# A change to a kernel

A Trainium2 kernel in Tile for eight cores. Each change is traced through the code before it is run; then its result is given, and at the end why.

## The inputs

The reference program's inputs, by name, type and shape, before any split over the cores:

~~~text
x: bfloat16 [2708, 512]
adj: bfloat16 [2708, 2708]
L0_gnn_W: bfloat16 [512, 512]
L0_gnn_b: bfloat16 [512]
L2_gnn_W_sa: bfloat16 [512, 512]
L2_gnn_a_sa: bfloat16 [1, 1024]
L2_gnn_W_gcnb: bfloat16 [512, 512]
L2_gnn_b_gcnb: bfloat16 [512]
L2_gnn_Wa: bfloat16 [1, 1024]
L2_gnn_ba: bfloat16 [1]
L2_gnn_Wb: bfloat16 [1, 1024]
L2_gnn_bb: bfloat16 [1]
L3_gnn_weight: bfloat16 [512, 512]
~~~

## The kernel

This version passes the check below.

~~~python
import math
from concourse import bass, mybir
from concourse.kernels.custom_comms.operand import DstId, remote_transfer
from concourse.libnrt import PhysicalAddress, get_dma_mask_from_physical, logical_to_physical_core_id
BF = mybir.dt.bfloat16
F16 = mybir.dt.float16
F32 = mybir.dt.float32
A = mybir.AluOpType
AF = mybir.ActivationFunctionType
N = 2708
D = 512
NT = 22
OWN = 339
ROWS = [(0, 128), (128, 128), (256, 83)]
PIECES = [(0, 8), (8, 16), (16, 22)]
E_SHIFT = 64.0
def kt(t):
    return 128 if t < 16 else 112 if t < NT - 1 else 100
def k0(t):
    return 128 * t if t < 16 else 2048 + 112 * (t - 16)
def input_shard_spec():
    return {}
def kernel(tc, ins, outs):
    nc = tc.nc
    x, adj, out = ins["x"], ins["adj"], outs[0]
    groups = [list(range(8))]
    from contextlib import ExitStack
    with ExitStack() as es:
        cpool = es.enter_context(tc.sbuf_pool(name="const", bufs=1))
        wk = es.enter_context(tc.sbuf_pool(name="work", bufs=2))
        pp = es.enter_context(tc.psum_pool(name="ps", bufs=8))
        def const(shape, dt, name):
            return cpool.tile(shape, dt, name=name)
        def bank(dt=F32):
            return pp.tile([128, 512 if dt == F32 else 1024], dt, name="bank", tag="bank")
        yg = cpool.tile([128, NT, D], F16, name="yg", tag="yg")
        x1g = cpool.tile([128, NT, D], F16, name="x1g", tag="x1g")
        x2g = const([128, NT, D], F16, "x2g")
        bag = const([128, NT, D], BF, "bag")
        srg = const([128, NT], F32, "srg")
        ces = ExitStack()
        cc = ces.enter_context(
            tc.collective(
                replica_groups=groups,
                shared_outs=[yg[:], x1g[:], x2g[:], bag[:], srg[:]],
                sems=15,
            )
        )
        sem_i = [0]
        E = mybir.EngineType
        es.enter_context(tc.manual_schedule(engines={E.PE, E.DVE, E.Activation, E.Pool, E.SP}))
        def gather(dst, src, p, width):
            nonlocal cc
            sem = cc.sems[sem_i[0]]
            sem_i[0] += 1
            t0, t1 = PIECES[p]
            q, m = (16, 128) if p < 2 else (14, 84)
            d = dst[: 8 * q, t0:t1, :] if width > 1 else dst[: 8 * q, t0:t1]
            pat = "R (c q) f -> S (q R) c f" if width > 1 else "R (c q) f -> S (q R) (c f)"
            inc = cc.remote_dma_broadcast_einops(d, src[:m], remote_sem=sem, repeat=pat, sizes={"q": q})
            cc.wait_inc(sem, inc, acquire=[d])
        warm = const([128, 1], F32, "warm")
        w0n = cpool.tile([128, 4, D], BF, name="w0n", tag="wn")
        nc.scalar.dma_start(out=w0n[:], in_=ins["L0_gnn_W"][:].rearrange("(t p) f -> p t f", p=128))
        pid = nc.sync.partition_id()
        pid = nc.s_assert_within(nc.sync.snap(pid), 0, 7)
        lrow = nc.s_assert_within(nc.sync.snap(pid - (pid // 4) * 4 + 2704), 2704, 2707)
        av = adj[0:2704, :].rearrange("(m r) f -> r m f", r=8)
        xv = x[0:2704, :].rearrange("(m r) f -> r m f", r=8)
        natall = cpool.tile([128, 3, N], BF, name="natall", tag="nat")
        nat = [natall[:, i, :] for i in range(3)]
        xo = [cpool.tile([128, D], BF, name=f"xo{i}", tag=f"xo{i}") for i in range(3)]
        for i, (o, n) in enumerate(ROWS):
            m = min(n, 338 - o)
            if i < 2:
                nc.sync.dma_start(out=xo[i][:m], in_=xv[bass.ds(pid, 1), o : o + m, :])
            if i == 1:
                nc.sync.dma_start(out=xo[2][:82], in_=xv[bass.ds(pid, 1), 256:338, :])
                nc.sync.dma_start(out=xo[2][82:83], in_=x[bass.ds(lrow, 1), :])
            nc.sync.dma_start(out=nat[i][:m], in_=av[bass.ds(pid, 1), o : o + m, :])
            if m < n:
                nc.sync.dma_start(out=nat[i][m:n], in_=adj[bass.ds(lrow, 1), :])
        b0b = const([128, D], BF, "b0b")
        nc.sync.dma_start(out=b0b[:], in_=ins["L0_gnn_b"][:].unsqueeze(0).broadcast_to([128, D]))
        nc.vector.memset(warm[:], 0.0)
        nc.scalar.activation(warm[:], warm[:], AF.Sqrt)
        identb = const([128, 128], BF, "identb")
        nc.gpsimd.memset(identb[:], 0.0)
        nc.gpsimd.affine_select(
            out=identb[:], in_=identb[:], pattern=[[-1, 128]], compare_op=A.not_equal, fill=1.0, base=0,
            channel_multiplier=1,
        )
        identh = const([128, 128], F16, "identh")
        nc.gpsimd.tensor_copy(identh[:], identb[:])
        onesh = const([128, 128], F16, "onesh")
        nc.vector.memset(onesh[:], 1.0)
        ones16 = const([128, 1], F16, "ones16")
        nc.vector.memset(ones16[:], 16.0)
        eps = const([128, 1], F32, "eps")
        nc.vector.memset(eps[:], 1e-5)
        nhalf = const([128, 1], F32, "nhalf")
        nc.gpsimd.memset(nhalf[:], -0.5)
        nc.vector.memset(srg[:], 0.0)
        adjT = const([128, NT, OWN], BF, "adjT")
        nc.vector.memset(adjT[96:128, 16:22, :], 0.0)
        def last_rows(w, rhs, between):
            o, n = ROWS[2]
            sT = wk.tile([128, 4, 83], F16, name="sT", tag="sT", bufs=1)
            def turn(f):
                nc.tensor.transpose(tr[:n, f * 128 : f * 128 + 128], sT[:, f, :], identh[:])
            for f in range(4):
                av = bank()
                for t in range(NT):
                    k = kt(t)
                    nc.tensor.matmul(
                        av[:, :n], rhs[:k, t, f * 128 : f * 128 + 128], w[:k, t, o : o + n],
                        start=t == 0, stop=t == NT - 1,
                    )
                nc.scalar.copy(sT[:, f, :], av[:, :n])
            between()
            tr = bank(F16)
            for f in range(4):
                turn(f)
            return tr
        def zt():
            return wk.tile([128, D], F32, name="z", tag="z", bufs=4)
        def small(name, w=1):
            return wk.tile([128, w], F32, name=name, tag=name, bufs=4)
        def rpow(dst, src):
            nc.gpsimd.tensor_tensor(dst, src, nhalf[: src.shape[0]], A.pow)
        def w3_half(h):
            pb = bank(BF)
            for k in range(2):
                f = 2 * h + k
                for o in range(4):
                    c = k * 512 + o * 128
                    nc.tensor.transpose(pb[:, c : c + 128], w3n[:, o, f * 128 : f * 128 + 128], identb[:])
            return pb
        pbw = bank()
        for _ in range(7):
            nc.tensor.matmul(
                pbw[:], onesh[:], onesh[:].unsqueeze(1).broadcast_to([128, 4, 128]), start=True, stop=True
            )
        w0t = cpool.tile([128, 4, D], BF, name="w0t", tag="wt")
        incT = const([128, NT, OWN], F16, "incT")
        scr = incT[:, 0:8, :].rearrange("p a b -> p (a b)")[:, 0:N]
        rs3 = const([128, 3], F32, "rs3")
        d3 = const([128, 3], F32, "d3")
        c3 = const([128, 3], F32, "c3")
        nc.vector.memset(c3[:], 1.0)
        nc.vector.memset(rs3[:], 1.0)
        dd = [d3[:, i : i + 1] for i in range(3)]
        ys = [cpool.tile([128, D], F16, name=f"ys{i}", tag=f"ys{i}") for i in range(3)]
        nc.vector.memset(ys[2][64:96], 0.0)
        xT = cpool.tile([128, 4, OWN], BF, name="xT", tag="xT")
        act_copy, dve_copy = nc.scalar.copy, nc.vector.tensor_copy
        def nat_transposes(i, a, b, eng):
            o, n = ROWS[i]
            pb = bank(BF)
            for t in range(a, b):
                k = kt(t)
                c = (t - a) * 128
                nc.tensor.transpose(pb[:k, c : c + n], nat[i][:n, k0(t) : k0(t) + k], identb[:n, :n])
            pv = pb[:].rearrange("p (a b) -> p a b", a=8)
            if b < NT:
                eng(adjT[:, a:b, o : o + n], pv[:, : b - a, :n])
            else:
                eng(adjT[:112, a : b - 1, o : o + n], pv[:112, : b - 1 - a, :n])
                eng(adjT[:100, b - 1, o : o + n], pv[:100, b - 1 - a, :n])
        def count(i):
            n = ROWS[i][1]
            nc.vector.tensor_scalar(scr[:n], nat[i][:n], 0.0, 0.0, A.is_gt, A.add, accum_out=c3[:n, i : i + 1])
        def row_sum(i):
            n = ROWS[i][1]
            nc.vector.tensor_scalar(scr[:n], nat[i][:n], 1.0, 1.0, A.mult, A.add, accum_out=rs3[:n, i : i + 1])
            rpow(dd[i][:n], rs3[:n, i : i + 1])
        def x_transposes(i, eng):
            o, n = ROWS[i]
            pb = bank(BF)
            for f in range(4):
                nc.tensor.transpose(pb[:, f * 128 : f * 128 + n], xo[i][:n, f * 128 : f * 128 + 128], identb[:n, :n])
            eng(xT[:, :, o : o + n], pb[:, 0:512].rearrange("p (a b) -> p a b", a=4)[:, :, 0:n])
        yacc = [None] * 3
        def y_matmul(i):
            o, n = ROWS[i]
            yacc[i] = bank()
            for f in range(4):
                nc.tensor.matmul(yacc[i][:n], xT[:, f, o : o + n], w0t[:, f, :], start=f == 0, stop=f == 3)
        def y_out(i):
            n = ROWS[i][1]
            nc.scalar.activation(ys[i][:n], yacc[i][:n], AF.Identity, scale=dd[i][:n])
            gather(yg, ys[i], i, D)
        for h, eng in ((0, act_copy), (1, dve_copy)):
            pb = bank(BF)
            for k in range(2):
                f = 2 * h + k
                for o in range(4):
                    c = k * 512 + o * 128
                    nc.tensor.transpose(pb[:, c : c + 128], w0n[:, o, f * 128 : f * 128 + 128], identb[:])
            eng(w0t[:, 2 * h : 2 * h + 2, :], pb[:].rearrange("p (a b) -> p a b", a=2))
        x_transposes(0, act_copy)
        y_matmul(0)
        row_sum(0)
        x_transposes(1, act_copy)
        x_transposes(2, act_copy)
        y_out(0)
        nat_transposes(0, 0, 8, act_copy)
        row_sum(1)
        nat_transposes(0, 8, 16, dve_copy)
        y_matmul(1)
        nat_transposes(0, 16, 22, act_copy)
        y_out(1)
        nat_transposes(1, 0, 8, dve_copy)
        y_matmul(2)
        row_sum(2)
        nat_transposes(1, 8, 16, act_copy)
        nat_transposes(1, 16, 22, dve_copy)
        y_out(2)
        acc0 = [bank() for _ in range(2)] + [None]
        def rows_t(acc, w, rhs, i, ts):
            o, n = ROWS[i]
            for t in ts:
                k = kt(t)
                nc.tensor.matmul(acc[:n], w[:k, t, o : o + n], rhs[:k, t, :], start=t == 0, stop=t == NT - 1)
        def part_rows(acc, w, rhs, i, p):
            rows_t(acc, w, rhs, i, range(*PIECES[p]))
        part_rows(acc0[0], adjT, yg, 0, 0)
        nat_transposes(2, 0, 8, act_copy)
        count(0)
        count(1)
        nat_transposes(2, 8, 16, dve_copy)
        nat_transposes(2, 16, 22, act_copy)
        part_rows(acc0[1], adjT, yg, 1, 0)
        junk = const([1, 8], F16, "junk")
        nc.sync.dma_start(out=junk[:], in_=ys[2][0:1, 0:8])
        alb = const([128, 2, D], BF, "alb")
        nc.sync.dma_start(
            out=alb[:],
            in_=ins["L2_gnn_a_sa"][:].rearrange("a (k f) -> a k f", k=2).broadcast_to([128, 2, D]),
        )
        wsa = const([128, 4, D], BF, "wsa")
        nc.sync.dma_start(out=wsa[:], in_=ins["L2_gnn_W_sa"][:].rearrange("(t p) f -> p t f", p=128))
        wg = const([128, 4, D], BF, "wg")
        nc.sync.dma_start(out=wg[:], in_=ins["L2_gnn_W_gcnb"][:].rearrange("(t p) f -> p t f", p=128))
        w3n = cpool.tile([128, 4, D], BF, name="w3n", tag="wn")
        nc.sync.dma_start(out=w3n[:], in_=ins["L3_gnn_weight"][:].rearrange("(t p) f -> p t f", p=128))
        wab1 = const([128, 4, 2], BF, "wab1")
        wab2 = const([128, 2, D], BF, "wab2")
        bab = const([128, 2], BF, "bab")
        bgb = const([128, D], BF, "bgb")
        nc.sync.dma_start(out=bgb[:], in_=ins["L2_gnn_b_gcnb"][:].unsqueeze(0).broadcast_to([128, D]))
        for k, (w, b) in enumerate([("L2_gnn_Wa", "L2_gnn_ba"), ("L2_gnn_Wb", "L2_gnn_bb")]):
            with nc.allow_non_contiguous_dma(reason="small weight column"):
                nc.sync.dma_start(
                    out=wab1[:, :, k], in_=ins[w][0, 0:D].rearrange("(t p) -> p t", p=128)
                )
            nc.sync.dma_start(out=wab2[:, k, :], in_=ins[w][:, D : 2 * D].broadcast_to([128, D]))
            nc.sync.dma_start(out=bab[:, k : k + 1], in_=ins[b][:].unsqueeze(0).broadcast_to([128, 1]))
        def stats(z, n):
            st = small("st", 6)
            mv = small("mv", 2)
            nc.vector.bn_stats(st[:n], z[:n])
            nc.vector.bn_aggr(mv[:n], st[:n])
            return mv
        def std_of(mv, n):
            sd = small("sd")
            nc.scalar.activation(sd[:n], mv[:n, 1:2], AF.Sqrt, bias=eps[:n])
            return sd
        def rstd_of(mv, n):
            ve = small("ve")
            rs = small("rs")
            nc.vector.tensor_scalar(ve[:n], mv[:n, 1:2], 1e-5, None, A.add)
            rpow(rs[:n], ve[:n])
            return rs
        part_rows(acc0[0], adjT, yg, 0, 1)
        rows_t(acc0[0], adjT, yg, 0, range(16, 19))
        h3 = const([128, 3], F32, "h3")
        id3 = const([128, 3], F32, "id3")
        ideg = [id3[:, i : i + 1] for i in range(3)]
        hb = const([128, OWN], F16, "hb")
        pre = [cpool.tile([128, D], F32, name=f"pre{i}", tag=f"pre{i}") for i in range(3)]
        def pre_row(i):
            n = ROWS[i][1]
            nc.gpsimd.tensor_tensor(pre[i][:n], xo[i][:n], b0b[:n], A.add)
        def pre_row2(i):
            n = ROWS[i][1]
            dy = zt()
            nc.scalar.activation(dy[:n], ys[i][:n], AF.Identity, scale=dd[i][:n])
            nc.gpsimd.tensor_tensor(pre[i][:n], pre[i][:n], dy[:n], A.add)
        def inc_mask(a, b):
            s = (slice(None), slice(a, b), slice(None))
            nc.vector.tensor_scalar(incT[s], adjT[s], 0.0, None, A.is_gt)
        def inc_mul(a, b):
            s = (slice(None), slice(a, b), slice(None))
            nc.vector.tensor_tensor(
                incT[s], incT[s], hb[:].unsqueeze(1).broadcast_to([128, b - a, OWN]), A.mult
            )
        def inc_add(a, b, eng=nc.vector):
            s = (slice(None), slice(a, b), slice(None))
            eng.tensor_tensor(incT[s], incT[s], adjT[s], A.add)
        count(2)
        for i in range(3):
            pre_row(i)
        pre_row2(0)
        cm = const([128, 3], F32, "cm")
        nc.vector.tensor_scalar(cm[:], c3[:], 1e-24, None, A.max)
        nc.gpsimd.tensor_tensor(h3[:], cm[:], nhalf[:].broadcast_to([128, 3]), A.pow)
        pre_row2(1)
        pre_row2(2)
        inc_mask(0, 8)
        hc = const([128, 3], F32, "hc")
        nc.vector.tensor_scalar(hc[:], h3[:], 60000.0, None, A.min)
        pbh = bank()
        for i, (o, n) in enumerate(ROWS):
            dg = wk.tile([128, 128], F16, name="dgh", tag="dgh", bufs=8)
            nc.vector.tensor_scalar(dg[:n, :n], identb[:n, :n], hc[:n, i : i + 1], None, A.mult)
            nc.tensor.matmul(pbh[:, o : o + n], onesh[:n, :], dg[:n, :n], start=True, stop=True)
        rows_t(acc0[0], adjT, yg, 0, range(19, 22))
        nc.scalar.copy(hb[:], pbh[:, :OWN])
        inc_mask(8, 22)
        x1 = [cpool.tile([128, D], F16, name=f"x1_{i}", tag=f"x1_{i}") for i in range(3)]
        nc.gpsimd.memset(x1[2][64:96], 0.0)
        vcol = const([128, 4, 2], F32, "vcol")
        vb = const([128, 2, D], F16, "vb")
        def v_product(j):
            k, f = 1 - j // 4, j % 4
            pr = wk.tile([128, D], F32, name="vprod", tag="vprod", bufs=2)
            nc.gpsimd.tensor_tensor(pr[:], wsa[:, f, :], alb[:, k, :], A.mult)
            nc.scalar.activation(pr[:], pr[:], AF.Copy, accum_out=vcol[:, f, k : k + 1])
        def l0_end(i, fill, vs=()):
            n = ROWS[i][1]
            z = zt()
            nc.vector.scalar_tensor_tensor(z[:n], acc0[i][:n, :D], dd[i][:n], pre[i][:n], A.mult, A.add)
            mv = stats(z, n)
            sd = std_of(mv, n)
            for v in vs:
                v_product(v)
            fill()
            rs = small("rs")
            nc.vector.reciprocal(rs[:n], sd[:n])
            nc.vector.tensor_scalar(x1[i][:n], z[:n], mv[:n, 0:1], rs[:n], A.subtract, A.mult)
            gather(x1g, x1[i], i, D)
        inc_mul(0, 4)
        v_product(0)
        l0_end(0, lambda: inc_mul(4, 7), (1, 2))
        inc_mul(7, 8)
        inc_add(0, 4)
        part_rows(acc0[1], adjT, yg, 1, 1)
        part_rows(acc0[1], adjT, yg, 1, 2)
        v_product(3)
        l0_end(1, lambda: inc_add(4, 7), (4, 5))
        inc_add(7, 8)
        inc_mul(8, 16)
        for t in range(12, 16):
            inc_add(t, t + 1, nc.gpsimd)
        acc1 = [bank() for _ in range(2)] + [None]
        acc0[2] = last_rows(adjT, yg, lambda: rows_t(acc1[0], incT, x1g, 0, range(0, 4)))
        rows_t(acc1[0], incT, x1g, 0, range(4, 8))
        part_rows(acc1[1], incT, x1g, 1, 0)
        vdiag = {}
        def v_diag(k):
            for f in range(4):
                dg = wk.tile([128, 128], F16, name="dgh", tag="dgh", bufs=8)
                nc.gpsimd.tensor_tensor(dg[:], identb[:], vcol[:, f, k : k + 1].broadcast_to([128, 128]), A.mult)
                vdiag[k, f] = dg
        l0_end(2, lambda: inc_add(8, 12))
        part_rows(acc1[0], incT, x1g, 0, 1)
        rows_t(acc1[1], incT, x1g, 1, range(8, 12))
        v_product(6)
        v_product(7)
        inc_mul(16, 22)
        inc_add(16, 22)
        v_diag(1)
        v_diag(0)
        dg1 = const([128, 3], F32, "dg1")
        nc.vector.tensor_tensor(dg1[:], c3[:], h3[:], A.mult)
        nc.vector.scalar_tensor_tensor(dg1[:], rs3[:], -1.0, dg1[:], A.add, A.add)
        nc.vector.reciprocal(id3[:], dg1[:])
        scr2 = const([128, D], F16, "scr2")
        x2 = [const([128, D], F16, f"x2_{i}") for i in range(3)]
        sl = [const([128, 1], F32, f"sl{i}") for i in range(3)]
        sr = [const([128, 1], F32, f"sr{i}") for i in range(3)]
        nc.gpsimd.memset(x2[2][64:96], 0.0)
        nc.gpsimd.memset(sr[2][64:96], 0.0)
        slb = const([128, OWN], F16, "slb")
        cl = const([128, 3], F32, "cl")
        nc.gpsimd.memset(cl[:], 1.0)
        xd = [const([128, 2], F32, f"xd{i}") for i in range(3)]
        def dot(i, row, dst):
            n = ROWS[i][1]
            nc.vector.scalar_tensor_tensor(scr2[:n], x2[i][:n], 1.0, row[:n], A.mult, A.mult, accum_out=dst)
        diag = {}
        def sl_slow(i):
            n = ROWS[i][1]
            pr = wk.tile([128, D], F32, name="vprod", tag="vprod", bufs=2)
            nc.gpsimd.tensor_tensor(pr[:n], x2[i][:n], vb[:n, 0, :], A.mult)
            nc.scalar.activation(pr[:n], pr[:n], AF.Copy, accum_out=sl[i][:n])
        def sl_diag(i, eng):
            n = ROWS[i][1]
            dg = wk.tile([128, 128], F16, name="dgs", tag="dgs", bufs=3)
            eng.tensor_tensor(dg[:n, :n], identb[:n, :n], sl[i][:n].broadcast_to([n, n]), A.mult)
            diag[i] = dg
        def sr_dot(i):
            n = ROWS[i][1]
            dot(i, vb[:, 1, :], sr[i][:n])
        def l1_end(i, fill=None):
            n = ROWS[i][1]
            z = zt()
            nc.vector.scalar_tensor_tensor(z[:n], acc1[i][:n, :D], ideg[i][:n], x1[i][:n], A.mult, A.add)
            mv = stats(z, n)
            sd = std_of(mv, n)
            if fill:
                fill()
            rs = small("rs")
            nc.vector.reciprocal(rs[:n], sd[:n])
            nc.vector.tensor_scalar(x2[i][:n], z[:n], mv[:n, 0:1], rs[:n], A.subtract, A.mult)
            gather(x2g, x2[i], i, D)
        def l1_xd(i, k):
            n = ROWS[i][1]
            xdr = small("xdr")
            dot(i, wab2[:, k, :], xdr[:n])
            nc.vector.tensor_scalar(xd[i][:n, k : k + 1], xdr[:n], bab[:n, k : k + 1], 0.5, A.add, A.mult)
        mnz = cpool.tile([128, NT, OWN], F16, name="mnz", tag="nat")
        def mnz_part(a, b):
            nc.vector.tensor_scalar(mnz[:, a:b, :], adjT[:, a:b, :], 0.0, None, A.not_equal)
        mnz_part(0, 22)
        part_rows(acc1[0], incT, x1g, 0, 2)
        rows_t(acc1[1], incT, x1g, 1, range(12, 16))
        for k in (1, 0):
            pb = bank()
            for f in range(4):
                nc.tensor.matmul(pb[:, f * 128 : f * 128 + 128], onesh[:], vdiag[k, f][:], start=True, stop=True)
            nc.scalar.copy(vb[:, k, :], pb[:])
        l1_end(0)
        part_rows(acc1[1], incT, x1g, 1, 2)
        l1_end(1, lambda: sr_dot(0))
        gather(srg, sr[0], 0, 1)
        gacc = [bank() for _ in range(4)]
        GT = cpool.tile([128, 4, OWN], F16, name="GT", tag="GT")
        def g_part(f, p):
            g_t(f, range(*PIECES[p]))
        def g_t(f, ts):
            for t in ts:
                k = kt(t)
                nc.tensor.matmul(
                    gacc[f][:, :OWN], x2g[:k, t, f * 128 : f * 128 + 128], adjT[:k, t, :],
                    start=t == 0, stop=t == NT - 1,
                )
        acc1[2] = last_rows(incT, x1g, lambda: g_t(0, range(0, 3)))
        g_t(0, range(3, 8))
        for f in range(1, 3):
            g_part(f, 0)
        g_t(3, range(0, 4))
        sl_slow(0)
        def fill2():
            sl_slow(1)
            sr_dot(1)
        l1_end(2, fill2)
        dot(2, vb[:, 0, :], sl[2][:83])
        sl_diag(2, nc.vector)
        sl_diag(0, nc.gpsimd)
        sl_diag(1, nc.gpsimd)
        gather(srg, sr[1], 1, 1)
        sr_dot(2)
        gather(srg, sr[2], 2, 1)
        nc.scalar.activation(warm[:], warm[:], AF.Exp)
        pbs = bank()
        def sl_row(i):
            o, n = ROWS[i]
            nc.tensor.matmul(pbs[:, o : o + n], onesh[:n, :], diag[i][:n, :n], start=True, stop=True)
        for i in range(3):
            sl_row(i)
        nc.scalar.copy(slb[:], pbs[:, :OWN])
        g_t(3, range(4, 8))
        eT = incT
        srs = const([128, NT], F32, "srs")
        es2 = const([128, 2, OWN], F32, "es2")
        def e_shift(p):
            a, b = PIECES[p]
            nc.vector.tensor_scalar(srs[:, a:b], srg[:, a:b], -0.01, math.log(E_SHIFT), A.mult, A.add)
        def e_pair(t0):
            k = kt(t0)
            for t in (t0, t0 + 1):
                u = wk.tile([128, OWN], F16, name="u", tag="u", bufs=6)
                nc.vector.tensor_scalar(u[:k], slb[:k], srg[:k, t : t + 1], 0.0, A.add, A.max)
                nc.scalar.activation(eT[:k, t, :], u[:k], AF.Exp, bias=srs[:k, t : t + 1], scale=-0.99)
        def e_mask(t0):
            k = kt(t0)
            s = (slice(0, k), slice(t0, t0 + 2), slice(None))
            nc.vector.tensor_tensor(eT[s], eT[s], mnz[s], A.mult)
            if t0 == 0:
                nc.gpsimd.tensor_copy(es2[:], eT[s])
            else:
                nc.gpsimd.tensor_tensor(es2[:k], es2[:k], eT[s], A.add)
        def gt_out(f):
            nc.vector.tensor_copy(GT[:, f, :], gacc[f][:, :OWN])
        e_shift(0)
        e_pair(0)
        e_pair(2)
        e_mask(0)
        e_pair(4)
        e_mask(2)
        e_pair(6)
        e_mask(4)
        for f in range(4):
            g_part(f, 1)
        e_shift(1)
        e_pair(8)
        e_mask(6)
        e_pair(10)
        e_mask(8)
        e_pair(12)
        e_mask(10)
        e_pair(14)
        for f in range(4):
            g_part(f, 2)
        e_shift(2)
        gt_out(0)
        e_pair(16)
        gt_out(1)
        e_pair(18)
        e_mask(12)
        gt_out(2)
        gt_out(3)
        e_pair(20)
        e_mask(14)
        e_mask(16)
        e_mask(18)
        e_mask(20)
        bwt = cpool.tile([128, 4, D], BF, name="bwt", tag="wt")
        tb = [cpool.tile([128, D], F32, name=f"tb{i}", tag=f"pre{i}") for i in range(3)]
        aa = const([128, 2, 3], F32, "aa")
        ET = cpool.tile([128, 4, OWN], F16, name="ET", tag="xT")
        x3 = [cpool.tile([128, D], F16, name=f"x3_{i}", tag=f"ys{i}") for i in range(3)]
        bas = [cpool.tile([128, D], BF, name=f"bas{i}", tag=f"x1_{i}") for i in range(3)]
        nc.gpsimd.memset(bas[2][64:96], 0.0)
        xb = [None] * 3
        pbb = bank()
        def l2_b(i):
            o, n = ROWS[i]
            xb[i] = bank()
            for f in range(4):
                nc.tensor.matmul(xb[i][:n], GT[:, f, o : o + n], wg[:, f, :], start=f == 0, stop=f == 3)
            for f in range(4):
                nc.tensor.matmul(
                    pbb[:n, 2 * i : 2 * i + 2], GT[:, f, o : o + n], wab1[:, f, :], start=f == 0, stop=f == 3
                )
            nc.scalar.copy(tb[i][:n], xb[i][:n])
        def l2_gates():
            nc.vector.memset(aa[:], 0.0)
            for i in range(3):
                n = ROWS[i][1]
                for k in range(2):
                    nc.scalar.activation(
                        aa[:n, k, i : i + 1], pbb[:n, 2 * i + k : 2 * i + k + 1], AF.Tanh,
                        bias=xd[i][:n, k : k + 1], scale=0.5,
                    )
            nc.vector.tensor_scalar(aa[:], aa[:], 0.5, 0.5, A.mult, A.add)
        def l2_bias():
            for i in range(3):
                n = ROWS[i][1]
                bga = zt()
                nc.scalar.activation(bga[:n], bgb[:n], AF.Identity, scale=aa[:n, 1, i : i + 1])
                nc.vector.scalar_tensor_tensor(tb[i][:n], tb[i][:n], aa[:n, 1, i : i + 1], bga[:n], A.mult, A.add)
        for i in range(3):
            l2_b(i)
        eshb = wk.tile([128, 1024], F16, name="esh", tag="vprod", bufs=2)
        esh = eshb[:, 0 : 2 * OWN].rearrange("p (a b) -> p a b", a=2)
        s3 = const([128, 3], F32, "s3")
        nc.gpsimd.memset(s3[:], 1.0)
        def e_sums():
            esb = bank()
            for i, (o, n) in enumerate(ROWS):
                for h in range(2):
                    nc.tensor.matmul(
                        esb[:n, i : i + 1], esh[:, h, o : o + n], ones16[:], start=h == 0, stop=h == 1
                    )
            nc.vector.tensor_tensor(s3[:, 0:2], esb[:, 0:2], cl[:, 0:2], A.mult)
            nc.vector.tensor_tensor(s3[:83, 2:3], esb[:83, 2:3], cl[:83, 2:3], A.mult)
            nc.vector.tensor_scalar(s3[:], s3[:], 1e-5 * E_SHIFT, None, A.add)
            nc.vector.reciprocal(s3[:], s3[:])
            nc.vector.tensor_tensor(s3[:], s3[:], cl[:], A.mult)
            nc.vector.tensor_tensor(s3[:], s3[:], aa[:, 0, :], A.mult)
        def e_rows(i, hooks):
            o, n = ROWS[i]
            for f in range(4):
                acc = bank()
                for t in range(NT):
                    k = kt(t)
                    nc.tensor.matmul(
                        acc[:, :n], x2g[:k, t, f * 128 : f * 128 + 128], eT[:k, t, o : o + n],
                        start=t == 0, stop=t == NT - 1,
                    )
                nc.scalar.copy(ET[:, f, o : o + n], acc[:, :n])
                hook = hooks.get((i, f))
                if hook:
                    hook()
        vv = [None] * 3
        xa = [None] * 3
        zz = [None] * 3
        def l2_mm(i):
            o, n = ROWS[i]
            xa[i] = bank()
            for f in range(4):
                nc.tensor.matmul(xa[i][:n], ET[:, f, o : o + n], wsa[:, f, :], start=f == 0, stop=f == 3)
        def l2_v(i):
            n = ROWS[i][1]
            vv[i] = zt()
            nc.vector.scalar_tensor_tensor(vv[i][:n], xa[i][:n], s3[:n, i : i + 1], tb[i][:n], A.mult, A.add)
            nc.scalar.activation(vv[i][:n], vv[i][:n], AF.Tanh, scale=0.5)
        def l2_end(i):
            o, n = ROWS[i]
            z = vv[i]
            nc.vector.scalar_tensor_tensor(z[:n], z[:n], 0.5, x2[i][:n], A.mult, A.add)
            mv = stats(z, n)
            nc.vector.tensor_scalar(bas[i][:n], z[:n], mv[:n, 0:1], None, A.is_gt)
            gather(bag, bas[i], i, D)
            zz[i] = (z, mv)
        def l2_norm(i):
            n = ROWS[i][1]
            z, mv = zz[i]
            rs = rstd_of(mv, n)
            nc.vector.tensor_scalar(x3[i][:n], z[:n], mv[:n, 0:1], rs[:n], A.subtract, A.mult)
        def e_first():
            for i in range(3):
                for k in range(2):
                    l1_xd(i, k)
        def e_gates():
            for i in range(3):
                m = ROWS[i][1]
                nc.scalar.activation(cl[:m, i : i + 1], sl[i][:m], AF.Exp, scale=-0.01)
            l2_gates()
            nc.vector.tensor_scalar(esh, es2[:], 0.0625, None, A.mult)
        def e_out(i):
            l2_v(i)
            l2_end(i)
        hooks = {
            (0, 0): e_first, (0, 2): e_gates, (0, 3): l2_bias, (1, 0): e_sums, (1, 1): lambda: e_out(0),
            (2, 0): lambda: e_out(1),
        }
        e_rows(0, hooks)
        l2_mm(0)
        e_rows(1, hooks)
        wtr = [w3_half(0)]
        l2_mm(1)
        e_rows(2, hooks)
        wtr.append(w3_half(1))
        l2_mm(2)
        e_out(2)
        for h in range(2):
            nc.scalar.activation(bwt[:, 2 * h : 2 * h + 2, :], wtr[h][:].rearrange("p (a b) -> p a b", a=2), AF.Sign)
        for i in range(3):
            l2_norm(i)
        nc.scalar.activation(warm[:], warm[:], AF.Sqrt)
        ces.close()
        outa = cpool.tile([128, NT, D], BF, name="outa", tag="yg")
        outb = cpool.tile([128, NT, D], BF, name="outb", tag="x1g")
        nc.vector.memset(outa[:, 0:8, :], 0.0)
        nc.vector.memset(outa[:, 8:16, :], 0.0)
        nc.gpsimd.memset(outb[:, 0:8, :], 0.0)
        og = [outa[:, 0:8, :], outa[:, 8:16, :], outb[:, 0:8, :]]
        cc = es.enter_context(
            tc.collective(replica_groups=groups, shared_outs=[outa[:], outb[:]], sems=3, stream="out")
        )
        def send_rows(i, src):
            n = ROWS[i][1]
            for arm in tc.SwitchCoreId([E.Pool], n=256):
                rank = arm.logical % 8
                base = arm.logical - rank
                phys = [logical_to_physical_core_id(base + r, arm.node_id_4, trn_type="TRN2") for r in range(8)]
                assert phys[rank] == arm.pa.phys
                masks = [get_dma_mask_from_physical(p, phys[0]) for p in phys]
                pa = PhysicalAddress.from_phys(phys[0])
                cc.remote_dma_fused(
                    [
                        remote_transfer(
                            dst_ids=[DstId(rid=pa.rid, pnc=pa.pnc)],
                            dma_engine_mask=masks[rank],
                            remote_sem=cc.sems[i].sem,
                            src=src[:n],
                            dst=og[i][:n, rank, :],
                        )
                    ]
                )
                if rank == 0:
                    cc.wait_inc(cc.sems[i], sum(bin(m).count("1") for m in masks), acquire=[og[i][:n]])
        BT = cpool.tile([128, 4, OWN], F16, name="BT", tag="GT")
        accs = {}
        def l3_part(i, pieces):
            for f in range(4):
                l3_f(i, f, pieces)
        def l3_f(i, f, pieces):
                o, n = ROWS[i]
                if (i, f) not in accs:
                    accs[i, f] = bank()
                acc = accs[i, f]
                for p in pieces:
                    for t in range(*PIECES[p]):
                        k = kt(t)
                        nc.tensor.matmul(
                            acc[:, :n], bag[:k, t, f * 128 : f * 128 + 128], adjT[:k, t, o : o + n],
                            start=t == 0, stop=t == NT - 1,
                        )
                if 2 in pieces:
                    nc.scalar.copy(BT[:, f, o : o + n], acc[:, :n])
        def l3_end(i):
            o, n = ROWS[i]
            z = zt()
            nh = 2 if i == 2 else 1
            w = D // nh
            st = wk.tile([128, 2, 6], F32, name="st2", tag="st2", bufs=2)
            mv = small("mv", 2)
            for h in range(nh):
                ps = bank()
                c = slice(w * h, w * h + w)
                for f in range(4):
                    nc.tensor.matmul(ps[:n, :w], BT[:, f, o : o + n], bwt[:, f, c], start=f == 0, stop=f == 3)
                nc.vector.scalar_tensor_tensor(z[:n, c], ps[:n, :w], 0.0, x3[i][:n, c], A.max, A.add)
                nc.vector.bn_stats(st[:n, h, :], z[:n, c])
            nc.vector.bn_aggr(mv[:n], st[:n, :nh, :])
            sd = std_of(mv, n)
            rs = small("rs")
            nc.vector.reciprocal(rs[:n], sd[:n])
            zo = cpool.tile([128, D], BF, name=f"zo{i}", tag=f"xo{i}")
            nc.vector.tensor_scalar(zo[:n], z[:n], mv[:n, 0:1], rs[:n], A.subtract, A.mult)
            send_rows(i, zo)
            m = min(n, 338 - o)
            nc.sync.dma_start(
                out=out[8 * o : 8 * (o + m), :].rearrange("(p r) f -> p r f", r=8), in_=og[i][:m]
            )
            if m < n:
                nc.scalar.dma_start(out=out[8 * (o + m) : N, :].unsqueeze(0), in_=og[i][m:n, 0:4, :])
        l3_part(0, [0])
        l3_part(0, [1])
        l3_part(1, [0])
        l3_part(0, [2])
        l3_f(1, 0, [1, 2])
        l3_end(0)
        for f in range(1, 4):
            l3_f(1, f, [1, 2])
        l3_f(2, 0, [0, 1])
        l3_end(1)
        l3_f(2, 0, [2])
        for f in range(1, 4):
            l3_f(2, f, [0, 1, 2])
        l3_end(2)
~~~

## The check

Each version is built for the chip and then run in the instruction-level simulator with its race detector on. The run must end, and the outputs must be finite and agree with the reference within bounds. A version can fail by a data race, a semaphore race, a deadlock, NaN or inf, wrong values, a read of memory that it has not written, or a refusal by the build. The simulator fills memory that was never written with NaN and refuses most reads of bytes that still belong to an earlier tile. Tile gives a tile its slot at its first write; tiles of one tag take their slots in the order in which the code first writes them, while other ready work may be reordered; a deadlock over slots is found when the kernel is built. The race detector takes semaphore waits and drains, with what follows from them, as order. Queue order serves between TensorE's matmuls and transposes, except in the row-tile case below; on another engine it does not order a compute instruction's write after an earlier compute instruction's read, whatever the distance. It also counts as data races, when nothing orders them, two engines on one PSUM bank and 32-partition quadrant, reads included; two matmuls from different row tiles of one tiling mode into one bank and quadrant; and two Pool instructions in which different Q7 cores both read or both write the same 16 partitions, the cores being counted from each operand's start partition. A wait on an engine's compute instruction covers its earlier compute instructions. Most reads of SBUF or PSUM bytes last written under another tensor's name are refused, padding included.

## Change 1, to the kernel above

~~~diff
--- before.py
+++ after.py
@@ -80,8 +80,6 @@
             nc.sync.dma_start(out=nat[i][:m], in_=av[bass.ds(pid, 1), o : o + m, :])
             if m < n:
                 nc.sync.dma_start(out=nat[i][m:n], in_=adj[bass.ds(lrow, 1), :])
-        b0b = const([128, D], BF, "b0b")
-        nc.sync.dma_start(out=b0b[:], in_=ins["L0_gnn_b"][:].unsqueeze(0).broadcast_to([128, D]))
         nc.vector.memset(warm[:], 0.0)
         nc.scalar.activation(warm[:], warm[:], AF.Sqrt)
         identb = const([128, 128], BF, "identb")
@@ -102,7 +100,7 @@
         nc.gpsimd.memset(nhalf[:], -0.5)
         nc.vector.memset(srg[:], 0.0)
         adjT = const([128, NT, OWN], BF, "adjT")
-        nc.vector.memset(adjT[96:128, 16:22, :], 0.0)
+        nc.gpsimd.memset(adjT[96:128, 16:22, :], 0.0)
         def last_rows(w, rhs, between):
             o, n = ROWS[2]
             sT = wk.tile([128, 4, 83], F16, name="sT", tag="sT", bufs=1)
@@ -151,7 +149,7 @@
         nc.vector.memset(rs3[:], 1.0)
         dd = [d3[:, i : i + 1] for i in range(3)]
         ys = [cpool.tile([128, D], F16, name=f"ys{i}", tag=f"ys{i}") for i in range(3)]
-        nc.vector.memset(ys[2][64:96], 0.0)
+        nc.gpsimd.memset(ys[2][64:96], 0.0)
         xT = cpool.tile([128, 4, OWN], BF, name="xT", tag="xT")
         act_copy, dve_copy = nc.scalar.copy, nc.vector.tensor_copy
         def nat_transposes(i, a, b, eng):
@@ -170,9 +168,17 @@
         def count(i):
             n = ROWS[i][1]
             nc.vector.tensor_scalar(scr[:n], nat[i][:n], 0.0, 0.0, A.is_gt, A.add, accum_out=c3[:n, i : i + 1])
+        rsa = const([128, 1], F32, "rsa")
         def row_sum(i):
             n = ROWS[i][1]
-            nc.vector.tensor_scalar(scr[:n], nat[i][:n], 1.0, 1.0, A.mult, A.add, accum_out=rs3[:n, i : i + 1])
+            h = 1120 if i == 0 else 0
+            if h:
+                nc.scalar.activation(scr[:n, :h], nat[i][:n, :h], AF.Copy, accum_out=rsa[:n])
+            nc.vector.tensor_scalar(
+                scr[:n, h:], nat[i][:n, h:], 1.0, 1.0, A.mult, A.add, accum_out=rs3[:n, i : i + 1]
+            )
+            if h:
+                nc.vector.tensor_tensor(rs3[:n, i : i + 1], rs3[:n, i : i + 1], rsa[:n], A.add)
             rpow(dd[i][:n], rs3[:n, i : i + 1])
         def x_transposes(i, eng):
             o, n = ROWS[i]
@@ -190,7 +196,7 @@
             n = ROWS[i][1]
             nc.scalar.activation(ys[i][:n], yacc[i][:n], AF.Identity, scale=dd[i][:n])
             gather(yg, ys[i], i, D)
-        for h, eng in ((0, act_copy), (1, dve_copy)):
+        for h, eng in ((0, dve_copy), (1, dve_copy)):
             pb = bank(BF)
             for k in range(2):
                 f = 2 * h + k
@@ -201,9 +207,13 @@
         x_transposes(0, act_copy)
         y_matmul(0)
         row_sum(0)
-        x_transposes(1, act_copy)
-        x_transposes(2, act_copy)
+        x_transposes(1, dve_copy)
+        x_transposes(2, dve_copy)
         y_out(0)
+        b0b = const([128, D], BF, "b0b")
+        junk = const([1, 16], F16, "junk")
+        nc.sync.dma_start(out=junk[:, 0:8], in_=ys[0][0:1, 0:8])
+        nc.sync.dma_start(out=b0b[:], in_=ins["L0_gnn_b"][:].unsqueeze(0).broadcast_to([128, D]))
         nat_transposes(0, 0, 8, act_copy)
         row_sum(1)
         nat_transposes(0, 8, 16, dve_copy)
@@ -231,8 +241,7 @@
         nat_transposes(2, 8, 16, dve_copy)
         nat_transposes(2, 16, 22, act_copy)
         part_rows(acc0[1], adjT, yg, 1, 0)
-        junk = const([1, 8], F16, "junk")
-        nc.sync.dma_start(out=junk[:], in_=ys[2][0:1, 0:8])
+        nc.sync.dma_start(out=junk[:, 8:16], in_=ys[2][0:1, 0:8])
         alb = const([128, 2, D], BF, "alb")
         nc.sync.dma_start(
             out=alb[:],
@@ -653,14 +662,9 @@
             l2_norm(i)
         nc.scalar.activation(warm[:], warm[:], AF.Sqrt)
         ces.close()
-        outa = cpool.tile([128, NT, D], BF, name="outa", tag="yg")
-        outb = cpool.tile([128, NT, D], BF, name="outb", tag="x1g")
-        nc.vector.memset(outa[:, 0:8, :], 0.0)
-        nc.vector.memset(outa[:, 8:16, :], 0.0)
-        nc.gpsimd.memset(outb[:, 0:8, :], 0.0)
-        og = [outa[:, 0:8, :], outa[:, 8:16, :], outb[:, 0:8, :]]
+        og = [yg[:, 0:8, :].bitcast(BF), yg[:, 8:16, :].bitcast(BF), x1g[:, 0:8, :].bitcast(BF)]
         cc = es.enter_context(
-            tc.collective(replica_groups=groups, shared_outs=[outa[:], outb[:]], sems=3, stream="out")
+            tc.collective(replica_groups=groups, shared_outs=[yg[:], x1g[:]], sems=3, stream="out")
         )
         def send_rows(i, src):
             n = ROWS[i][1]
@@ -706,13 +710,14 @@
         def l3_end(i):
             o, n = ROWS[i]
             z = zt()
-            nh = 2 if i == 2 else 1
-            w = D // nh
-            st = wk.tile([128, 2, 6], F32, name="st2", tag="st2", bufs=2)
+            cuts = [0, 128, 320, 512] if i == 2 else [0, 512]
+            nh = len(cuts) - 1
+            st = wk.tile([128, 3, 6], F32, name="st2", tag="st2", bufs=2)
             mv = small("mv", 2)
             for h in range(nh):
                 ps = bank()
-                c = slice(w * h, w * h + w)
+                c = slice(cuts[h], cuts[h + 1])
+                w = cuts[h + 1] - cuts[h]
                 for f in range(4):
                     nc.tensor.matmul(ps[:n, :w], BT[:, f, o : o + n], bwt[:, f, c], start=f == 0, stop=f == 3)
                 nc.vector.scalar_tensor_tensor(z[:n, c], ps[:n, :w], 0.0, x3[i][:n, c], A.max, A.add)
~~~

### Trace

1. Hunks in order.
 - `b0b` and its DMA leave the head.
 - `adjT[96:128, 16:22]` memset moves from DVE to Pool.
 - `ys[2][64:96]` memset moves from DVE to Pool.
 - New `rsa` [128,1] F32. For i=0, `row_sum` splits at column 1120 between ACT and DVE, with one DVE add.
 - Both `w0t` copies go to DVE.
 - `x_transposes(1)` and `(2)` go to DVE. After `y_out(0)` come `b0b`, `junk` [1,16], a DMA from `ys[0]` and the `b0b` load, all on SP.
 - The later `junk` allocation goes; its DMA writes `junk[:, 8:16]`.
 - `outa`, `outb` and three memsets go. `og` is a bitcast view of `yg` and `x1g`, which enter the second collective.
 - `l3_end(2)` uses widths 128, 192, 192, and `st2` grows to [128,3,6].

2. Pool memset of `adjT`. Start partition 96, 32 partitions, SBUF: legal. Later writers are `eng(adjT[:112, a : b - 1, ...])` and the [:100] form, on ACT and DVE, so the overlap at 96..111 is a cross-engine write-after-write that Tile sees. Does another Pool instruction touch these bytes with other cores? `inc_add(t, t + 1, nc.gpsimd)` reads `adjT` for t=12..15 only; the memset covers t=16..21. On `adjT` itself the two accesses are also read against write. Closed for these bytes. Rows 112..127 remain zero for `inc_mask` and `mnz_part`.

3. Pool memset of `ys[2][64:96]`. `y_out(2)` on ACT then writes rows 0..82, and the gather reads `src[:84]`, so row 83 is the memset's zero. `pre_row2` reads `ys` on ACT, and `x3` on tag `ys2` is written by DVE. No other Pool compute instruction touches `ys[2]`. Closed for these bytes.

4. `row_sum(0)`. ACT writes `scr[:128, 0:1120]` and `rsa`; DVE writes `scr[:, 1120:2708]` and `rs3[:,0:1]`. `scr` is 2708 of the 8*339=2712 fp16 elements of `incT[:, 0:8]`, so both slices are inside and disjoint.
 Does the value survive? The old form must yield 1 + sum, since `dg1` takes `rs3 - 1` as the row sum; hence the second constant seeds the accumulation once. New: (1 + sum of columns 1120..2707) + sum of columns 0..1119, the same number. `rsa` is overwritten rather than added to, as `vcol` in `v_product` has no initial value either. `row_sum(1)` and `(2)` take h=0, where `scr[:n, 0:]` is the old operand.

5. The add reads `rs3`, just written by the accumulator output of the preceding DVE instruction. The Trainium skill's VectorE page warns that such a read can be stale without a semaphore. Tile emits waits for tracked read-after-write. `rsa` comes from ACT and is likewise tracked. Both inputs start at partition 0, so the quadrant hang condition does not arise. `rpow` on Pool follows the add through `rs3`. `row_sum(1)` on DVE rewrites `scr[:, 0:1120]` after ACT: a tracked overlap. Copy is an activation function already used with `accum_out`, and the accumulator is F32.

6. DVE copies for `w0t` and `xT`: PSUM bf16 in, SBUF bf16 out, one PSUM input, legal. Deadlock by bank slots? The `bank()` order is unchanged: pbw, two weight banks, x0, yacc0, x1, x2, nat0 fill eight; the ninth takes a slot whose last use is already traced. On DVE the x1 copy follows the row sum, which needs only DMAs and the ACT Copy; ACT reaches that Copy after the x0 copy. PE waits on no later item. No cycle.

7. SP queue. The `junk[:, 0:8]` DMA waits for `y_out(0)` on ACT, which needs `dd[0]`, `yacc[0]` and loads already issued on SP or ACT. Nothing before `y_out(0)` needs a load behind the junk DMA, and `b0b` is first read in `pre_row`. The two junk writes are disjoint bytes, and nobody reads them. The `ys[0]` gather only reads its source, so the junk read does not conflict. `x3[0]` on tag `ys0` comes long after.

8. Space, since the total is near the limit. With 32-byte padding the const pool before is: four gather buffers 90112, `natall` 16256, `adjT`+`incT` 29888, `wn`+`wt` 8192, `wsa`+`wg` 8192, `pre` 6144, `xo`/`ys`/`x1`/`x2` 12288, `alb`/`wab2`/`vb` 6144, `xT`/`GT`/`es2` 8160, the 1024-byte `b0b`/`bgb`/`scr2` 3072, `hb`/`slb` 1408, identities and ones 768, small tiles 1088; sum 191712.
 Work pool: sT 672, z 8192, smalls 768, dgh 2048, vprod 4096, dgs 768, u 4224, st2 128; sum 20896. Total 212608 against about 212,800.
 The change adds `rsa` 32 and `st2` 2*(96-64)=64; `junk` stays in 32. New total 212704, below by about 100. It fits, though narrowly, on a limit that the SBUF page gives as approximate.

9. `og` over `yg` and `x1g`. Are all bytes written under that name? On rank 0, eight senders write `og[i][:n, rank, :]`, covering rank 0..7, and the output DMAs read `[:m]` and `[m:n, 0:4]`. On ranks 1..7 the same SP DMAs read old data: gathers of pieces 0 and 1 write `yg[:128, 0:8]` and `[:128, 8:16]` (8*16=128 partitions), and piece 0 of `x1g` fills `x1g[:128, 0:8]`. Nothing is unwritten, and no other tensor's name is involved.

10. Can the old fp16 bits be NaN as bf16? bf16 non-finite needs exponent bits 0x7F80; an fp16 pattern with these bits set has its own exponent all ones, hence is itself non-finite. The gathered fp16 values are finite, so the bitcast is too. Those ranks wrote zeros to `out` before, so their rows cannot be what the check compares.

11. Could a peer write rank 0's `yg` while rank 0's PE still reads it? The removed memsets had carried that order through the slot. The peer's `send_rows(0, zo)` needs `l3_part(0, [2])`, which needs bag piece 2 from every core, rank 0 included. Rank 0 sends it after `bas[2]`, which needs `l2_mm(2)`, later on PE than `last_rows(adjT, yg, ...)` and `last_rows(incT, x1g, ...)`. A wait on PE covers earlier PE work. So every read of `yg` and `x1g` precedes each send by semaphores. The earlier incoming gathers were awaited by `cc.wait_inc` before those reads. Closed independently of what the new collective's opening waits for, whose code is not printed. Semaphore count `sems=3` and the wait sum are untouched.

12. `l3_end(2)`: cuts 0..128, 128..320, 320..512 cover 512 once. Each `ps` is a fresh bank with width at most 192. `st[:n, :3, :]` is fully written before `bn_aggr`. Are unequal pieces combined correctly? The six-number records must carry counts for a weighted merge; the Trainium skill does not say. Six values per record fit count, mean and squared deviation for two halves, which makes unequal widths exact. The third `ps` takes a slot freed by copies already traced, so no cycle.

13. Weighing. No fault was followed to a failure. The riskiest new access is the remote write into `yg`/`x1g`, closed by the bag dependency through `bas[2]` and `l3_part(0, [2])`. Residual doubts are the unequal statistics pieces, the narrow space margin, and acceptance of the bitcast view by the second collective. The forecast is a pass.

Verdict before the run: it passes the check (chance of passing: 85 in 100).

### Result

The version passed the check.

## Why change 1 passed

A near version read memory that it had not written, or went out of bounds:

~~~text
concourse.bass_interp.WorkerFailure: Worker process crashed during simulation: 2 (exit code 1), 3 (exit code 1), 4 (exit code 1), 5 (exit code 1), 6 (exit code 1), 7 (exit code 1), 8 (exit code 1)
Worker 2 raised RuntimeError: Attempt to read data for sbuf tensor outa_1573 (id: 196) accessed memory that's potentially conflicting with
- yg_103 (line 36, id: 6)
(The other workers' errors are in this exception's `raised`, and on stderr.)
~~~

From that version to this one:

~~~diff
--- before.py
+++ after.py
@@ -663,9 +663,7 @@
         nc.scalar.activation(warm[:], warm[:], AF.Sqrt)
         ces.close()
-        outa = cpool.tile([128, NT, D], BF, name="outa", tag="yg")
-        outb = cpool.tile([128, NT, D], BF, name="outb", tag="x1g")
-        og = [outa[:, 0:8, :], outa[:, 8:16, :], outb[:, 0:8, :]]
+        og = [yg[:, 0:8, :].bitcast(BF), yg[:, 8:16, :].bitcast(BF), x1g[:, 0:8, :].bitcast(BF)]
         cc = es.enter_context(
-            tc.collective(replica_groups=groups, shared_outs=[outa[:], outb[:]], sems=3, stream="out")
+            tc.collective(replica_groups=groups, shared_outs=[yg[:], x1g[:]], sems=3, stream="out")
         )
         def send_rows(i, src):
~~~

The change could most easily have broken at the output staging. On seven cores nothing arrives in `og`, yet every core runs `nc.sync.dma_start(out=out[8 * o : 8 * (o + m), :]..., in_=og[i][:m])`. In the passing kernel three memsets of `outa` and `outb` wrote those bytes first under their own names; the change removes them.

The near version had no memsets either but kept `outa` and `outb` as new tiles on tags `yg` and `x1g`. Its message shows the result: reading `outa_1573` on worker 2 met bytes of `yg_103`. Workers 2 to 8 crashed. Worker 1 is not listed, which fits the `rank == 0` core, whose staging is filled under the new name by eight senders; that mapping is likely, not printed.

The deciding rule, from the check and the message: most reads of SBUF or PSUM bytes last written under another tensor's name are refused, the read of `outa_1573` among them. The line `og = [yg[:, 0:8, :].bitcast(BF), ...]` keeps the name, and the layer-0 and layer-1 gathers wrote exactly those blocks, so the reads are of `yg`'s and `x1g`'s own bytes. `shared_outs=[yg[:], x1g[:]]` makes the same tiles the remote destination. Old fp16 values reread as bf16 stay finite, and those cores' `out` held zeros before.

On a chip. No chip run of this version is shown, and a pass in the simulator leaves that open.

The trace in hindsight. Step 9 decided it, with step 11 for the peers' writes into buffers formerly read by PE.

Step 6 holds in "The `bank()` order is unchanged: pbw, two weight banks, x0, yacc0, x1, x2, nat0 fill eight": the order and the eight are right, and "the ninth takes a slot whose last use is already traced" is loose rather than wrong. Step 9 is false in one detail, "the same SP DMAs": the read of `og[i][m:n, 0:4, :]` is issued by `nc.scalar.dma_start`, from ACT, and nothing in the step's conclusion turns on it.

Step 8's 212704 against about 212,800 rests on assumed padding. The pass settles that the space suffices and the build takes the bitcast view, and that the three unequal pieces in `l3_end(2)` agree within the check's bounds. Step 10's last clause and step 12's record layout were guesses; the run fits both.

To carry over. When memsets of a staging tile are dropped because only one core receives data, check what the other cores' unconditional reads find there: bytes written under the same tile's name, or a new name over an earlier tile.
